# Re-timing of the first tile, the prologue's last weight chunks and the final tile across ScalarE, VectorE and TensorE, with the low-rank projection split into a high and a low pass

A Trainium2 kernel in raw Bass, reviewed for correctness before it was run.

## The reference

~~~python
import numpy as np
import jax
import jax.numpy as jnp
def _softmax(x, axis=-1):
    return jax.nn.softmax(x, axis=axis)
def _gelu(x):
    return jax.nn.gelu(x, approximate=True)
def _silu(x):
    return jax.nn.silu(x)
def _sigmoid(x):
    return jax.nn.sigmoid(x)
def _layernorm(x, axis=-1, eps=1e-05):
    m = jnp.mean(x, axis=axis, keepdims=True)
    v = jnp.var(x, axis=axis, keepdims=True)
    return (x - m) / jnp.sqrt(v + eps)
def _scatter_add(tgt, idx, src, axis=0):
    return tgt.at[idx].add(src)
def _segment_sum(src, seg, n):
    return jax.ops.segment_sum(src, seg, n)
kernel_name = 'mk_flamingo_gated_d1_seqx_r8_e96fe5'
def setup_inputs(seed: int=0):
    np.random.seed(seed)
    _w = jnp.asarray
    def _rec_inputs():
        import jax
        import jax.numpy as jnp
        _rk = jax.random.key(seed)
        x = -0.0003929 + 0.9999 * jax.random.normal(jax.random.fold_in(_rk, 1), (16, 64, 512), jnp.float32)
        _lenS = 64 - jax.random.randint(jax.random.fold_in(_rk, 7), (16,), 0, max(1, 64 // 4) + 1, jnp.int32)
        _lenS2 = 64 - jax.random.randint(jax.random.fold_in(_rk, 8), (16,), 0, max(1, 64 // 4) + 1, jnp.int32)
        _ctx_1024P = jax.random.normal(jax.random.fold_in(_rk, 11), (16, 16, 128), jnp.float32)
        _ctx_1024c = jax.random.dirichlet(jax.random.fold_in(_rk, 511), 0.3 * jnp.ones((16,), jnp.float32), (16, 64))
        _ctx_1024t = jnp.einsum('bsk,bkd->bsd', _ctx_1024c, _ctx_1024P)
        _ctx_1024t = _ctx_1024t * jax.lax.rsqrt(jnp.mean(jnp.square(_ctx_1024t)) + 1e-12) * 0.953939
        ctx_1024 = -1.39393e-06 + 0.999914 * (_ctx_1024t + 0.3 * jax.random.normal(jax.random.fold_in(_rk, 611), (16, 64, 128), jnp.float32))
        _g = jax.random.normal(jax.random.fold_in(_rk, 9001), (2, 1), jnp.float32)
        _g = jnp.sign(_g) * jnp.maximum(jnp.abs(_g), 1.0) + (_g == 0) * 1.0
        g_xattn = _g[0]
        g_ffn = _g[1]
        return (x, ctx_1024, g_xattn, g_ffn)
    x, ctx_1024, g_xattn, g_ffn = _rec_inputs()
    def _L0_xattn_setup():
        import jax, jax.numpy as jnp
        import numpy as np
        import math
        DIM_V = 64
        key = jax.random.key(seed)
        k1, k2, k3, k4, k5, k6 = jax.random.split(key, 6)
        B, C, N, M = (8, DIM_V, 512, 128)
        pcd_up = jax.random.normal(k1, (B, C, N), dtype=jnp.float32)
        pcd_down = jax.random.normal(k2, (B, C, M), dtype=jnp.float32)
        s = 1.0 / math.sqrt(C)
        Wq = jax.random.normal(k3, (C, C), dtype=jnp.float32) * s
        Wk = jax.random.normal(k4, (C, C), dtype=jnp.float32) * s
        Wv = jax.random.normal(k5, (C, C), dtype=jnp.float32) * s
        Wskip = jax.random.normal(k6, (C, C), dtype=jnp.float32) * s
        return {'pcd_up': pcd_up, 'pcd_down': pcd_down, 'Wq': Wq, 'Wk': Wk, 'Wv': Wv, 'Wskip': Wskip}
    _L0_xattn_all = _L0_xattn_setup()
    _L0_xattn_in = {k: v for k, v in _L0_xattn_all.items() if k in ('Wq', 'Wk', 'Wv', 'Wskip')}
    del _L0_xattn_all
    def _L0_ffn_setup():
        import jax, jax.numpy as jnp
        import numpy as np
        DIM = 512
        INTER = 1792
        SPARSITY = 32
        RANK = 16
        key = jax.random.key(seed)
        ks = jax.random.split(key, 5)
        B, T = (32, 1)
        x = jax.random.normal(ks[0], (B, T, DIM), dtype=jnp.float32)
        c1_w = jax.random.normal(ks[1], (RANK, DIM), dtype=jnp.float32) * (1.0 / np.sqrt(DIM))
        c2_w = jax.random.normal(ks[2], (INTER, RANK), dtype=jnp.float32) * (1.0 / np.sqrt(RANK))
        w1 = jax.random.normal(ks[3], (INTER, DIM), dtype=jnp.float32) * (1.0 / np.sqrt(DIM))
        w2t = jax.random.normal(ks[4], (INTER, DIM), dtype=jnp.float32) * (1.0 / np.sqrt(INTER))
        return {'x': x, 'c1_w': c1_w, 'c2_w': c2_w, 'w1': w1, 'w2t': w2t}
    _L0_ffn_all = _L0_ffn_setup()
    _L0_ffn_in = {k: v for k, v in _L0_ffn_all.items() if k in ('c1_w', 'c2_w', 'w1', 'w2t')}
    del _L0_ffn_all
    return {'x': x, 'ctx_1024': ctx_1024, 'g_xattn': g_xattn, 'g_ffn': g_ffn, 'L0_xattn_Wq': _L0_xattn_in['Wq'], 'L0_xattn_Wk': _L0_xattn_in['Wk'], 'L0_xattn_Wv': _L0_xattn_in['Wv'], 'L0_xattn_Wskip': _L0_xattn_in['Wskip'], 'L0_ffn_c1_w': _L0_ffn_in['c1_w'], 'L0_ffn_c2_w': _L0_ffn_in['c2_w'], 'L0_ffn_w1': _L0_ffn_in['w1'], 'L0_ffn_w2t': _L0_ffn_in['w2t']}
def reference(x, ctx_1024, g_xattn, g_ffn, L0_xattn_Wq, L0_xattn_Wk, L0_xattn_Wv, L0_xattn_Wskip, L0_ffn_c1_w, L0_ffn_c2_w, L0_ffn_w1, L0_ffn_w2t):
    import jax
    import jax.numpy as jnp
    def _L0_xattn_ref(pcd_up, pcd_down, Wq, Wk, Wv, Wskip):
        import jax, jax.numpy as jnp
        import numpy as np
        import math
        DIM_V = 64
        q = jnp.einsum('oc,bcn->bon', Wq, pcd_up)
        k = jnp.einsum('oc,bcm->bom', Wk, pcd_down)
        v = jnp.einsum('oc,bcm->bom', Wv, pcd_down)
        C = q.shape[1]
        scale = jnp.sqrt(jnp.asarray(C, dtype=q.dtype))
        energy = jnp.einsum('bcn,bcm->bnm', q, k) / scale
        attention = jax.nn.softmax(energy, axis=-1)
        x = jnp.einsum('bnm,bcm->bcn', attention, v)
        skip = jnp.einsum('oc,bcn->bon', Wskip, pcd_up)
        return skip + x
    def _L0_ffn_ref(x, c1_w, c2_w, w1, w2t):
        import jax, jax.numpy as jnp
        import numpy as np
        DIM = 512
        INTER = 1792
        SPARSITY = 32
        RANK = 16
        B, T, M = x.shape
        xf = x.reshape(B * T, M)
        inter = xf @ c1_w.T @ c2_w.T
        n_blocks = INTER // SPARSITY
        blk = inter.reshape(B * T, n_blocks, SPARSITY)
        idx = jnp.argmax(blk, axis=-1) + jnp.arange(0, INTER, SPARSITY)
        w1_g = w1[idx]
        w2_g = w2t[idx]
        h = jax.nn.relu(jnp.einsum('bkm,bm->bk', w1_g, xf))
        out = jnp.einsum('bk,bkm->bm', h, w2_g)
        return out.reshape(B, T, M)
    x = x + jnp.tanh(g_xattn[0]) * _L0_xattn_ref(_layernorm(x, axis=-1), ctx_1024, L0_xattn_Wq, L0_xattn_Wk, L0_xattn_Wv, L0_xattn_Wskip)
    x = x + jnp.tanh(g_ffn[0]) * _L0_ffn_ref(_layernorm(x, axis=-1), L0_ffn_c1_w, L0_ffn_c2_w, L0_ffn_w1, L0_ffn_w2t)
    return x
_drawn_inputs = setup_inputs
def setup_inputs(seed=0):
    import zlib
    import numpy as np
    out = dict(_drawn_inputs(seed))
    spreads = {}
    factors = {}
    for name, (base, spread) in spreads.items():
        noise = np.random.default_rng([zlib.crc32(name.encode()), seed]).standard_normal(out[name].shape)
        drawn = base * np.exp(spread * noise) if base else spread * noise
        out[name] = jnp.asarray(drawn.astype(out[name].dtype))
    for name, factor in factors.items():
        out[name] = (out[name] * factor).astype(out[name].dtype)
    return out
~~~

## The kernel before

This version passed the check below.

Parts that the change does not touch are left out, as marked.

~~~python
import concourse.bass as bass
from concourse import mybir
from contextlib import ExitStack
def flamingo_gated_layer(
    nc: bass.Bass,
    x: bass.AP,
    ctx: bass.AP,
    g_xattn: bass.AP,
    g_ffn: bass.AP,
    Wq: bass.AP,
    Wk: bass.AP,
    Wv: bass.AP,
    Wskip: bass.AP,
    c1_w: bass.AP,
    c2_w: bass.AP,
    w1: bass.AP,
    w2t: bass.AP,
    out: bass.AP,
):
    f32 = mybir.dt.float32
    f32r = mybir.dt.float32r
    bf16 = mybir.dt.bfloat16
    ALU = mybir.AluOpType
    ACT = mybir.ActivationFunctionType
    AX = mybir.AxisListType
    P = 128
    B, C, N = x.shape
    M = ctx.shape[2]
    R = c1_w.shape[0]
    F = w1.shape[0]
    BLK = 32
    TILES = B * C // P
    PAIR = P // C
    ND = N // P
    NF = F // P
    GF = 4
    GROUPS = [(g, min(GF, NF - g)) for g in range(0, NF, GF)]
    NG = len(GROUPS)
    GW = GF * P
    EPS = 1e-5
# ... lines 41 to 50 left out
    with stack:
        def sb(name, shape, dt=f32):
            return stack.enter_context(nc.sbuf_tensor(name, shape, dt))
        def bank(name):
            return stack.enter_context(nc.psum_tensor(name, [P, 512], f32))
        def sem(name):
            return stack.enter_context(nc.semaphore(name))
        w1T_hi = sb("w1T_hi", [P, ND, F], f32r)
        w1T_lo = sb("w1T_lo", [P, ND, F], f32r)
        w2_hi = sb("w2_hi", [P, NF, N], f32r)
        w2_lo = sb("w2_lo", [P, NF, N], f32r)
        c2T = sb("c2T", [P, F], f32r)
        c1T_parts = sb("c1T_parts", [P, ND, 2, P // 2 // R, R], f32r)
        G_hi = sb("G_hi", [P, P], f32r)
        G_lo = sb("G_lo", [P, P], f32r)
# ... lines 66 to 76 left out
        W_bd = sb("W_bd", [P, 4, P])
        c2_raw = sb("c2_raw", [P, NF, R])
        w2_stage = sb("w2_stage", [P, W2_SLOTS, N])
        rows = sb("rows", [P, TILES, N])
# ... lines 81 to 105 left out
        xf = sb("xf", [P, N])
        xfT_hi = sb("xfT_hi", [P, ND, P], f32r)
        xfT_lo = sb("xfT_lo", [P, ND, P], f32r)
        t_parts = sb("t_parts", [P, P], f32r)
        blk_max = sb("blk_max", [P, GW // BLK])
# ... lines 111 to 116 left out
        w1_stage = [rows[:, 2 + n, :] for n in range(TILES - 2)] + [h[:, n, :] for n in range(2)]
        c2_parts = w2_hi[:, NF // 2:, :].rearrange("p a b -> p (a b)")[:, 0:NF * P].rearrange("p (k a s r) -> p k a s r", a=P // 2 // R, s=2, r=R)
        inter_ps = [bank("inter0"), bank("inter1")]
        H_ps = [bank("H0"), bank("H1")]
        turn_ps = bank("turn")
# ... lines 122 to 192 left out
        xf_turned = sem("xf_turned")
        xfT_hi_ready = sem("xfT_hi_ready")
        xfT_lo_ready = sem("xfT_lo_ready")
        t_done = sem("t_done")
        t_hi_ready = sem("t_hi_ready")
# ... lines 198 to 212 left out
        CONSTS = 8
        def xf_bank(t):
            return att_ps[0] if isinstance(t, int) and t == 0 else H_ps[0]
        def v_ps(t):
            return ffn_ps[:, 0:M] if isinstance(t, int) and t == 0 else att_ps[0][:, M:2 * M]
        def h_turn_bank(t, g):
            if isinstance(t, int) and t == TILES - 1:
                return [turn_ps, att_ps[0], att_ps[1], turn_ps][g]
            return turn_ps
# ... lines 222 to 229 left out
        def three_passes(ps, lhs_hi, lhs_lo, rhs_hi, rhs_lo, start=True, stop=True):
            nc.tensor.matmul(ps, lhs_hi, rhs_hi, start=start, stop=False)
            nc.tensor.matmul(ps, lhs_hi, rhs_lo, start=False, stop=False)
            return nc.tensor.matmul(ps, lhs_lo, rhs_hi, start=False, stop=stop)
        c1_turned_rep = inter_ps[0][:, 0:ND * R].rearrange("p (d r) -> p d r", r=R).unsqueeze(2).to_broadcast([P, ND, P // 2 // R, R])
        block = stack.enter_context(nc.Block())
        @block.sync
        def _(sp):
            sp.dma_start(rows[:, 0, :], x_rows[:, 0, :]).then_inc(s_x[0], 16)
            for n, w in enumerate((Wk, Wq, Wv, Wskip)):
                sp.dma_start(W_in[:, n, :], w).then_inc(s_KQ if n < 2 else s_VS, 16)
                if n == 1:
                    sp.dma_start(ctx_all[:, 0, :], ctx_rows[:, 0, :]).then_inc(s_ctx[0], 16)
# ... lines 243 to 266 left out
            load_w2(4, 6)
            load_w1(11, NF)
            load_w2(6, 8)
            load_w2(8, NF)
            sp.wait_ge(w1_turned, NF)
            sp.dma_start(rows[:, 2:, :], x_rows[:, 2:, :]).then_inc(s_x[2], 16)
            with sp.Fori(0, TILES) as t:
# ... lines 274 to 277 left out
        def _(pool):
# ... lines 279 to 317 left out
            def w2_low(k0, k1):
                for k in range(k0, k1):
                    if k < W2_POOL:
                        pool.wait_ge(s_w2[k], 16)
                        nc.gpsimd.tensor_copy(w2_hi[:, k, :], w2_stage[:, k, :]).then_inc(w2_pool_hi_ready, 1)
                        pool.wait_ge(w2_pool_hi_ready, k + 1)
                    else:
                        pool.wait_ge(w2_hi_ready, k - W2_POOL + 1)
                    nc.gpsimd.tensor_tensor(w2_lo[:, k, :], w2_stage[:, k % W2_SLOTS, :], w2_hi[:, k, :].bitcast(f32),
# ... lines 327 to 333 left out
            pool.wait_ge(s_c2, 16)
            nc.gpsimd.tensor_copy(c2_parts[:, :, :, 0, :], c2_raw[:].unsqueeze(2).to_broadcast([P, NF, P // 2 // R, R])
                                  ).then_inc(c2_parts_ready, 1)
            pool.wait_ge(c2_parts_ready, 1)
            nc.gpsimd.tensor_tensor(c2_parts[:, :, :, 1, :], c2_raw[:].unsqueeze(2).to_broadcast([P, NF, P // 2 // R, R]),
                                    c2_parts[:, :, :, 0, :].bitcast(f32), ALU.subtract).then_inc(c2_parts_ready, 1)
            w2_low(0, W2_POOL)
            rstd2_step(0)
            def body(t):
# ... lines 343 to 352 left out
                if isinstance(t, int):
                    w2_low(12, NF)
            body(0)
            with pool.Fori(1, TILES - 1) as t:
                body(t)
        @block.scalar
        def _(act):
            def mean(t):
                nc.scalar.activation(centred[:], at_tile(rows, t), ACT.Copy, accum_out=x_sum[:]).then_inc(x_sum_ready, 1)
                ctx_high(t)
            def centre(t):
                act.wait_ge(neg_mean_ready, t)
                nc.scalar.activation(centred[:], centred[:], ACT.Identity, bias=neg_mean[:]).then_inc(centred_ready, 1)
# ... lines 366 to 384 left out
            def AV_high(t):
                act.wait_ge(AV_done, t + 1)
                A_high()
                v_high(t)
            def exps(t):
                for half in range(2):
                    act.wait_ge(neg_max_ready, t * 2 + half + 1)
# ... lines 392 to 399 left out
                    last.then_inc(exp_ready, 1)
            def PT_high(t):
                for half in range(2):
                    act.wait_ge(probs_turned, t * 2 + half + 1)
                    nc.scalar.activation(flat2(PT_hi[:, half, :, :]), att_ps[half][:], ACT.Copy).then_inc(PT_hi_ready, 1)
            def xfT_high(t):
                act.wait_ge(xf_turned, t + 1)
                nc.scalar.activation(flat(xfT_hi), xf_bank(t)[:], ACT.Copy).then_inc(xfT_hi_ready, 1)
            def t_high(t):
                act.wait_ge(t_done, t + 1)
                nc.scalar.activation(t_parts[:], inter_ps[0][:, 0:P], ACT.Copy).then_inc(t_hi_ready, 1)
            def hT_high(t, g):
                w = GROUPS[g][1] * P
                act.wait_ge(h_turned, t * NG + g + 1)
                nc.scalar.activation(hT_hi[:, g % 2, 0:w], h_turn_bank(t, g)[:, 0:w], ACT.Relu).then_inc(hT_hi_ready, 1)
            def w1_high(k0, k1):
                for k in range(k0, k1):
                    act.wait_ge(w1_turned, k + 1)
                    nc.scalar.activation(w1T_hi[:, :, k * P:(k + 1) * P], chunks(w1_banks[k]), ACT.Copy).then_inc(w1_hi_ready, 1)
            def w2_high(k0, k1):
                for k in range(k0, k1):
                    slot = k % W2_SLOTS
                    act.wait_ge(s_w2[slot], 16 * (k // W2_SLOTS + 1))
                    nc.scalar.activation(w2_hi[:, k, :], w2_stage[:, slot, :], ACT.Copy).then_inc(w2_hi_ready, 1)
            act.wait_ge(consts_ready, 2)
            nc.scalar.activation(tanh_g[:, 0:1], eps[:], ACT.Tanh).then_inc(tanh_ready, 1)
            ctx_high(0)
            act.wait_ge(wprod_ready, 1)
            nc.scalar.activation(G_hi[:], H_ps[0][:, 0:P], ACT.Copy, scale=float(C) ** -0.5).then_inc(whi_ready, 1)
            act.wait_ge(up_ready, 1)
            nc.scalar.activation(up_hi[:], up[:], ACT.Copy).then_inc(up_hi_ready, 1)
            act.wait_ge(consts_ready, CONSTS)
            act.wait_ge(A0_done, 1)
            A_high().then_inc(A0_hi_ready, 1)
            act.wait_ge(wprod_ready, 2)
            nc.scalar.activation(flat(WT_hi), H_ps[1][:, 0:2 * P], ACT.Copy).then_inc(whi_ready, 1)
            def c2_copy(g):
                k0, n = GROUPS[g]
                act.wait_ge(c2_turned, g + 1)
                nc.scalar.activation(c2T[:, k0 * P:(k0 + n) * P], inter_ps[g % 2][:, 0:n * P], ACT.Copy).then_inc(c2_ready, 1)
            w1_high(0, 1)
            exps(0)
            act.wait_ge(AV_done, 1)
            v_high(0)
            w1_high(1, 2)
            act.wait_ge(c1_turned, 1)
            nc.scalar.activation(c1T_parts[:, :, 0, :, :], c1_turned_rep, ACT.Copy).then_inc(c1_hi_ready, 1)
            w1_high(2, 4)
            PT_high(0)
            w1_high(4, 6)
            w2_high(W2_POOL, 4)
            act.wait_ge(s_g, 16 * 2)
            act.wait_ge(tanh_ready, 1)
            nc.scalar.activation(tanh_g[:], gates[:], ACT.Tanh).then_inc(tanh_ready, 1)
            c2_copy(0)
            c2_copy(1)
            w1_high(6, 9)
            act.wait_ge(s_x[1], 16)
            mean(1)
            w1_high(9, 10)
            xfT_high(0)
            w1_high(10, 11)
            centre(1)
            w1_high(11, 12)
            c2_copy(2)
            c2_copy(3)
            w1_high(12, NF)
            t_high(0)
            norm1(1)
            def body(t):
                first_tile = isinstance(t, int)
                if not first_tile:
                    mean(t + 1)
                    centre(t + 1)
                    norm1(t + 1)
                AV_high(t + 1)
                if first_tile:
                    w2_high(4, 6)
                hT_high(t, 0)
                if first_tile:
                    w2_high(6, 8)
                hT_high(t, 1)
                exps(t + 1)
                if first_tile:
                    w2_high(8, 10)
                PT_high(t + 1)
                hT_high(t, 2)
                if first_tile:
                    w2_high(10, 13)
                hT_high(t, 3)
                xfT_high(t + 1)
                if first_tile:
                    w2_high(13, NF)
                t_high(t + 1)
            body(0)
            act.wait_ge(s_x[2], 16)
            with act.Fori(1, TILES - 1) as t:
                body(t)
            for g in range(NG):
                hT_high(TILES - 1, g)
        @block.vector
        def _(dve):
            nc.vector.memset(c1_in[:], 0.0).then_inc(c1_zeroed, 1)
            nc.vector.memset(doubling[:], 2.0).then_inc(consts2_ready, 1)
            dve.wait_ge(consts2_ready, 1)
            nc.vector.memset(doubling[:].rearrange("p (b i) -> p b i", i=BLK)[:, :, 0:1], 0.0).then_inc(consts2_ready, 1)
            def A_low():
                for b in range(PAIR):
                    rs, cs = slice(b * C, (b + 1) * C), slice(b * M, (b + 1) * M)
                    last = nc.vector.tensor_tensor(A_lo[rs, cs], att_ps[0][rs, 0:M], A_hi[rs, cs].bitcast(f32), ALU.subtract)
                return last
            def v_low(t):
                nc.vector.tensor_tensor(v_lo[:, 0:2 * PAIR:PAIR + 1, :], v_ps(t).rearrange("p (b c) -> p b c", b=PAIR),
                                        v_hi[:, 0:2 * PAIR:PAIR + 1, :].bitcast(f32), ALU.subtract).then_inc(AV_lo_ready, 1)
            def AV_low(t):
                dve.wait_ge(AV_hi_ready, t + 1)
                A_low()
                v_low(t)
            def row_max(t, half):
                w = ND * PAIR // 2
                dve.wait_ge(energy_done, t * 2 + half + 1)
                nc.vector.tensor_reduce(neg_max[:, half * w:(half + 1) * w],
                                        att_ps[half][:].rearrange("p (k m) -> p k m", m=M), AX.X, ALU.max,
                                        negate=True).then_inc(neg_max_ready, 1)
            def inv_sums(t, half):
                w = ND * PAIR // 2
                dve.wait_ge(exp_ready, t * 2 + half + 1)
                nc.vector.reciprocal(inv_sum[:, half * w:(half + 1) * w], row_sum[:, half * w:(half + 1) * w]
                                     ).then_inc(inv_sum_ready, 1)
            def PT_low(t):
                for half in range(2):
                    dve.wait_ge(PT_hi_ready, t * 2 + half + 1)
                    nc.vector.tensor_tensor(flat2(PT_lo[:, half, :, :]), att_ps[half][:], flat2(PT_hi[:, half, :, :]).bitcast(f32),
                                            ALU.subtract).then_inc(PT_lo_ready, 1)
            def x2_step(t):
                dve.wait_ge(xattn_done, t + 1)
                nc.vector.scalar_tensor_tensor(at_tile(rows, t), att_ps[0][:], tanh_g[:, 0:1], at_tile(rows, t),
                                               ALU.mult, ALU.add).then_inc(x2_ready, 1)
                dve.wait_ge(consts2_ready, 2)
                dve.wait_ge(x2_ready, t + 1)
                nc.vector.bn_stats(stats2[:], at_tile(rows, t)).then_inc(stats2_ready, 1)
                dve.wait_ge(consts2_ready, 2)
                dve.wait_ge(stats2_ready, t + 1)
                nc.vector.bn_aggr(mv2[:], stats2[:]).then_inc(mv2_ready, 1)
# ... lines 544 to 546 left out
            def xfT_low(t):
                dve.wait_ge(xfT_hi_ready, t + 1)
                nc.vector.tensor_tensor(flat(xfT_lo), xf_bank(t)[:], flat(xfT_hi).bitcast(f32), ALU.subtract).then_inc(xfT_lo_ready, 1)
            def t_low(t):
                dve.wait_ge(t_hi_ready, t + 1)
                for rs in (slice(P // 4, P // 2), slice(3 * P // 4, P)):
                    last = nc.vector.tensor_tensor(t_parts[rs, :], inter_ps[0][rs, 0:P], t_parts[rs, :].bitcast(f32), ALU.subtract)
                last.then_inc(t_ready, 1)
            def w1_low(k0, k1):
                for k in range(k0, k1):
                    ks = slice(k * P, (k + 1) * P)
                    dve.wait_ge(w1_hi_ready, k + 1)
                    nc.vector.tensor_tensor(w1T_lo[:, :, ks], chunks(w1_banks[k]), w1T_hi[:, :, ks].bitcast(f32), ALU.subtract
                                            ).then_inc(w1_lo_ready, 1)
            def choose(t, g):
                find_max(t, g)
                scan(t, g)
            def find_max(t, g):
                w = GROUPS[g][1] * P
                n = t * NG + g
                dve.wait_ge(inter_done, n + 1)
                blocks = inter_ps[g % 2][:, 0:w].rearrange("p (b i) -> p b i", i=BLK)
                nc.vector.tensor_reduce(blk_max[:, 0:w // BLK], blocks, AX.X, ALU.max).then_inc(blk_max_ready, 1)
                dve.wait_ge(blk_max_ready, n + 1)
                nc.vector.tensor_tensor(is_max[:, 0:w].rearrange("p (b i) -> p b i", i=BLK), blocks,
                                        blk_max[:, 0:w // BLK].unsqueeze(2).to_broadcast([P, w // BLK, BLK]),
                                        ALU.is_equal).then_inc(is_max_ready, 1)
            def scan(t, g):
                w = GROUPS[g][1] * P
                n = t * NG + g
                dve.wait_ge(is_max_ready, n + 1)
                nc.vector.tensor_tensor_scan(first[:, g % 2, 0:w], doubling[:, 0:w], is_max[:, 0:w], 0.0,
                                             ALU.mult, ALU.add).then_inc(first_ready, 1)
            def mask(t, g):
                w = GROUPS[g][1] * P
                n = t * NG + g
                dve.wait_ge(H_done, n + 1)
                dve.wait_ge(first_ready, n + 1)
                nc.vector.scalar_tensor_tensor(h[:, g % 2, 0:w], first[:, g % 2, 0:w], 1.0, H_ps[g % 2][:, 0:w],
                                               ALU.is_equal, ALU.mult).then_inc(h_ready, 1)
            def hT_low(t, g):
                w = GROUPS[g][1] * P
                dve.wait_ge(hT_hi_ready, t * NG + g + 1)
                nc.vector.scalar_tensor_tensor(hT_lo[:, g % 2, 0:w], h_turn_bank(t, g)[:, 0:w], 0.0, hT_hi[:, g % 2, 0:w].bitcast(f32),
                                               ALU.max, ALU.subtract).then_inc(hT_lo_ready, 1)
            def result(t):
                dve.wait_ge(ffn_done, t + 1)
                nc.vector.scalar_tensor_tensor(at_tile(rows, t), ffn_ps[:], tanh_g[:, 1:2], at_tile(rows, t),
                                               ALU.mult, ALU.add).then_inc(out_ready, 1)
            nc.vector.memset(W_bd[:], 0.0).then_inc(consts2_ready, 1)
            dve.wait_ge(consts2_ready, 3)
            dve.wait_ge(s_x[0], 16)
            nc.vector.bn_stats(stats2[:], rows[:, 0, :]).then_inc(x0_stats_ready, 1)
            def W_copy(n):
                for b in range(PAIR):
                    last = nc.vector.tensor_copy(W_bd[b * C:(b + 1) * C, n:n + 2, b * C:(b + 1) * C], W_in[:, n:n + 2, :])
                last.then_inc(W_bd_ready, 1)
            dve.wait_ge(x0_stats_ready, 1)
            nc.vector.bn_aggr(mv2[:], stats2[:]).then_inc(x0_mv_ready, 1)
            dve.wait_ge(s_KQ, 16 * 2)
            W_copy(0)
            dve.wait_ge(rstd1_ready, 1)
            nc.vector.tensor_scalar(up[:], rows[:, 0, :], mv2[:, 0:1], rstd1[:], ALU.subtract, ALU.mult).then_inc(up_ready, 1)
            dve.wait_ge(whi_ready, 1)
            nc.vector.scalar_tensor_tensor(G_lo[:], H_ps[0][:, 0:P], float(C) ** -0.5, G_hi[:].bitcast(f32),
                                           ALU.mult, ALU.subtract).then_inc(wlo_ready, 1)
            dve.wait_ge(s_VS, 16 * 2)
            W_copy(2)
            dve.wait_ge(up_ready, 1)
            dve.wait_ge(up_hi_ready, 1)
            nc.vector.tensor_tensor(up_lo[:], up[:], up_hi[:].bitcast(f32), ALU.subtract).then_inc(up_lo_ready, 1)
            dve.wait_ge(consts_ready, CONSTS)
            dve.wait_ge(A0_hi_ready, 1)
            A_low().then_inc(A0_lo_ready, 1)
            dve.wait_ge(whi_ready, 2)
            nc.vector.tensor_tensor(flat(WT_lo), H_ps[1][:, 0:2 * P], flat(WT_hi).bitcast(f32), ALU.subtract).then_inc(wlo_ready, 1)
            w1_low(0, 1)
            row_max(0, 0)
            row_max(0, 1)
            for half in range(2):
                inv_sums(0, half)
                js = slice(half * ND // 2, (half + 1) * ND // 2)
                cols = slice(half * ND * PAIR // 2, (half + 1) * ND * PAIR // 2)
                pr = probs[:, js, :, :].rearrange("p j b m -> p (j b) m")
                dve.wait_ge(inv_sum_ready, half + 1)
                nc.vector.tensor_tensor(pr, pr, inv_sum[:, cols].unsqueeze(2).to_broadcast([P, ND * PAIR // 2, M]),
                                        ALU.mult).then_inc(probs_ready, 1)
            dve.wait_ge(c1_hi_ready, 1)
            nc.vector.tensor_tensor(c1T_parts[:, :, 1, :, :], c1_turned_rep, c1T_parts[:, :, 0, :, :].bitcast(f32),
                                    ALU.subtract).then_inc(c1_lo_ready, 1)
            dve.wait_ge(AV_hi_ready, 1)
            v_low(0)
            w1_low(1, 4)
            PT_low(0)
            w1_low(4, 6)
            dve.wait_ge(tanh_ready, 2)
            x2_step(0)
            w1_low(6, 7)
            xf_step(0)
            w1_low(7, 8)
            xfT_low(0)
            w1_low(8, NF)
            t_low(0)
            def body(t):
                first_tile = isinstance(t, int)
                find_max(t, 0)
                if first_tile:
                    AV_low(t + 1)
                scan(t, 0)
                if not first_tile:
                    result(t - 1)
                mask(t, 0)
                find_max(t, 1)
                if not first_tile:
                    AV_low(t + 1)
                hT_low(t, 0)
                scan(t, 1)
                mask(t, 1)
                row_max(t + 1, 0)
                row_max(t + 1, 1)
                hT_low(t, 1)
                find_max(t, 2)
                inv_sums(t + 1, 0)
                scan(t, 2)
                inv_sums(t + 1, 1)
                find_max(t, 3)
                mask(t, 2)
                scan(t, 3)
                PT_low(t + 1)
                hT_low(t, 2)
                mask(t, 3)
                x2_step(t + 1)
                xf_step(t + 1)
                hT_low(t, 3)
                xfT_low(t + 1)
                t_low(t + 1)
            body(0)
            with dve.Fori(1, TILES - 1) as t:
                body(t)
            t = TILES - 1
            choose(t, 0)
            result(t - 1)
            choose(t, 1)
            for g in range(NG):
                mask(t, g)
                hT_low(t, g)
                if g + 2 < NG:
                    choose(t, g + 2)
            result(t)
        @block.tensor
        def _(pe):
            def A():
                return three_passes(att_ps[0][:, 0:M], G_hi[:], G_lo[:], ctx_hi[:], ctx_lo[:])
            def v(t):
                three_passes(v_ps(t), ctx_hi[:], ctx_lo[:], WT_hi[:, 0, :], WT_lo[:, 0, :]).then_inc(AV_done, 1)
            def AV(t):
                pe.wait_ge(ctx_lo_ready, t + 1)
                wait_past(pe, x2_ready, t)
                A()
                v(t)
            def energy(t):
                if isinstance(t, int) and t == 0:
                    pe.wait_ge(A0_lo_ready, 1)
                else:
                    pe.wait_ge(AV_lo_ready, t + 1)
                pe.wait_ge(up_lo_ready, t + 1)
                for j in range(ND):
                    js = slice(j * P, (j + 1) * P)
                    cs = slice(j % 2 * PAIR * M, (j % 2 + 1) * PAIR * M)
                    last = three_passes(att_ps[j // 2][:, cs], up_hi[:, js], up_lo[:, js], A_hi[:], A_lo[:])
                    if j % 2:
                        last.then_inc(energy_done, 1)
            def turn_probs(t):
                for half in range(2):
                    pe.wait_ge(probs_ready, t * 2 + half + 1)
                    for b in range(PAIR):
                        for jj in range(ND // 2):
                            at = (b * ND // 2 + jj) * P
                            last = nc.tensor.transpose(att_ps[half][:, at:at + P], probs[:, half * ND // 2 + jj, b, :], ident[:])
                    last.then_inc(probs_turned, 1)
            def xattn(t):
                if isinstance(t, int) and t == 0:
                    pe.wait_ge(AV_lo_ready, 1)
                pe.wait_ge(PT_lo_ready, t * 2 + 1)
                three_passes(att_ps[0][:], WT_hi[:, 1, :], WT_lo[:, 1, :], up_hi[:], up_lo[:], True, False)
                pe.wait_ge(PT_lo_ready, t * 2 + 2)
                for b in range(PAIR):
                    vs = slice(PAIR * b, PAIR * (b + 1))
                    last = three_passes(att_ps[0][:], flat2(v_hi[:, vs, :]), flat2(v_lo[:, vs, :]), PT_hi[:, :, b, :], PT_lo[:, :, b, :],
                                        False, b == PAIR - 1)
                last.then_inc(xattn_done, 1)
            def turn_xf(t):
                pe.wait_ge(xf_ready, t + 1)
                for d in range(ND):
                    last = nc.tensor.transpose(xf_bank(t)[:, d * P:(d + 1) * P], xf[:, d * P:(d + 1) * P], ident[:])
                last.then_inc(xf_turned, 1)
            def low_rank(t):
                pe.wait_ge(xfT_lo_ready, t + 1)
                for d in range(ND):
                    c1 = c1T_parts[:, d, :, :, :].rearrange("p a b r -> p (a b r)")
                    nc.tensor.matmul(inter_ps[0][:, 0:P], c1, xfT_hi[:, d, :], start=d == 0, stop=False)
                    last = nc.tensor.matmul(inter_ps[0][:, 0:P], c1, xfT_lo[:, d, :], start=False, stop=d == ND - 1)
                last.then_inc(t_done, 1)
            def inter(t, g):
                k0, n = GROUPS[g]
                if g == 0:
                    pe.wait_ge(t_ready, t + 1)
                if g >= 2:
                    pe.wait_ge(is_max_ready, t * NG + g - 1)
                nc.tensor.matmul(inter_ps[g % 2][:, 0:n * P], t_parts[:], c2T[:, k0 * P:(k0 + n) * P],
                                 start=True, stop=True).then_inc(inter_done, 1)
            def H(t, g, part=None):
                k0, n = GROUPS[g]
                fs = slice(k0 * P, (k0 + n) * P)
                ps = H_ps[g % 2][:, 0:n * P]
                if g >= 2:
                    pe.wait_ge(h_ready, t * NG + g - 1)
                if part != 1:
                    for d in range(ND):
                        nc.tensor.matmul(ps, xfT_hi[:, d, :], w1T_hi[:, d, fs], start=d == 0, stop=False)
                        nc.tensor.matmul(ps, xfT_hi[:, d, :], w1T_lo[:, d, fs], start=False, stop=False)
                if part != 0:
                    for d in range(ND):
                        last = nc.tensor.matmul(ps, xfT_lo[:, d, :], w1T_hi[:, d, fs], start=False, stop=d == ND - 1)
                    last.then_inc(H_done, 1)
            def turn_h(t, g):
                pe.wait_ge(h_ready, t * NG + g + 1)
                if g >= 1 and h_turn_bank(t, g) is h_turn_bank(t, g - 1):
                    pe.wait_ge(hT_lo_ready, t * NG + g)
                for k in range(GROUPS[g][1]):
                    ks = slice(k * P, (k + 1) * P)
                    last = nc.tensor.transpose(h_turn_bank(t, g)[:, ks], h[:, g % 2, ks], ident[:])
                last.then_inc(h_turned, 1)
            def down(t, g, part=None):
                k0, n = GROUPS[g]
                ks = range(n) if part is None else range(part * n // 2, (part + 1) * n // 2)
                if ks[0] == 0:
                    pe.wait_ge(hT_lo_ready, t * NG + g + 1)
                    pe.wait_ge(w2_lo_ready, k0 + n)
                for k in ks:
                    fs = slice(k * P, (k + 1) * P)
                    last = three_passes(ffn_ps[:], hT_hi[:, g % 2, fs], hT_lo[:, g % 2, fs], w2_hi[:, k0 + k, :], w2_lo[:, k0 + k, :],
                                        k0 + k == 0, k0 + k == NF - 1)
                if k0 + ks[-1] == NF - 1:
                    last.then_inc(ffn_done, 1)
            def turn_w1(k0, k1):
                for k in range(k0, k1):
                    slot = k % W1_SLOTS
                    pe.wait_ge(s_w1[slot], 16 * (k // W1_SLOTS + 1))
                    before = [j for j in range(k) if w1_banks[j] is w1_banks[k]]
                    if before:
                        pe.wait_ge(w1_lo_ready, before[-1] + 1)
                    for d in range(ND):
                        last = nc.tensor.transpose(w1_banks[k][:, d * P:(d + 1) * P], w1_stage[slot][:, d * P:(d + 1) * P], ident[:])
                    last.then_inc(w1_turned, 1)
            pe.wait_ge(ident_ready, 1)
            pe.wait_ge(W_bd_ready, 1)
            nc.tensor.matmul(H_ps[0][:, 0:P], W_bd[:, 0, :], W_bd[:, 1, :], start=True, stop=True).then_inc(wprod_ready, 1)
            pe.wait_ge(ctx_lo_ready, 1)
            pe.wait_ge(wlo_ready, 1)
            A().then_inc(A0_done, 1)
            pe.wait_ge(W_bd_ready, 2)
            for n in range(2):
                last = nc.tensor.transpose(H_ps[1][:, n * P:(n + 1) * P], W_bd[:, 2 + n, :], ident[:])
            last.then_inc(wprod_ready, 1)
            turn_w1(0, 1)
            energy(0)
            pe.wait_ge(wlo_ready, 2)
            v(0)
            def turn_c1():
                pe.wait_ge(s_c1, 16)
                for d in range(ND):
                    last = nc.tensor.matmul(inter_ps[0][:, d * R:(d + 1) * R], c1_in[:, d * P:(d + 1) * P], ident[:, 0:R], start=True, stop=True)
                last.then_inc(c1_turned, 1)
            def turn_c2(g):
                k0, n = GROUPS[g]
                if g == 0:
                    pe.wait_ge(c2_parts_ready, 2)
                    pe.wait_ge(c1_lo_ready, 1)
                if g >= 2:
                    pe.wait_ge(c2_ready, g - 1)
                for k in range(n):
                    last = nc.tensor.transpose(inter_ps[g % 2][:, k * P:(k + 1) * P],
                                               c2_parts[:, k0 + k, :, :, :].rearrange("p a s r -> p (a s r)").bitcast(f32), ident[:])
                last.then_inc(c2_turned, 1)
            turn_w1(1, 2)
            turn_c1()
            turn_w1(2, 4)
            turn_probs(0)
            turn_w1(4, 6)
            turn_c2(0)
            turn_c2(1)
            xattn(0)
            turn_w1(6, 11)
            turn_xf(0)
            turn_c2(2)
            turn_c2(3)
            turn_w1(11, 12)
            pe.wait_ge(w1_lo_ready, 7)
            pe.wait_ge(xfT_hi_ready, 1)
            H(0, 0, 0)
            turn_w1(12, NF)
            pe.wait_ge(c1_lo_ready, 1)
            pe.wait_ge(c2_ready, NG)
            low_rank(0)
            H(0, 0, 1)
            def body(t):
                first_tile = isinstance(t, int)
                inter(t, 0)
                inter(t, 1)
                if not first_tile:
                    H(t, 0)
                AV(t + 1)
                if first_tile:
                    pe.wait_ge(w1_lo_ready, NF)
                    H(t, 1)
                inter(t, 2)
                turn_h(t, 0)
                if not first_tile:
                    H(t, 1)
                energy(t + 1)
                if first_tile:
                    down(t, 0)
                    turn_h(t, 1)
                    inter(t, 3)
                else:
                    turn_h(t, 1)
                    inter(t, 3)
                    down(t, 0)
                H(t, 2)
                turn_probs(t + 1)
                turn_h(t, 2)
                H(t, 3)
                xattn(t + 1)
                down(t, 1)
                turn_h(t, 3)
                down(t, 2, 0)
                turn_xf(t + 1)
                down(t, 2, 1)
                low_rank(t + 1)
                down(t, 3)
            body(0)
            with pe.Fori(1, TILES - 1) as t:
                body(t)
            t = TILES - 1
            inter(t, 0)
            inter(t, 1)
            H(t, 0)
            H(t, 1)
            turn_h(t, 0)
            inter(t, 2)
            H(t, 2)
            turn_h(t, 1)
            inter(t, 3)
            down(t, 0)
            H(t, 3)
            turn_h(t, 2)
            down(t, 1)
            turn_h(t, 3)
            down(t, 2)
            down(t, 3)
_INS = ['x', 'ctx_1024', 'g_xattn', 'g_ffn', 'L0_xattn_Wq', 'L0_xattn_Wk', 'L0_xattn_Wv', 'L0_xattn_Wskip',
        'L0_ffn_c1_w', 'L0_ffn_c2_w', 'L0_ffn_w1', 'L0_ffn_w2t']
def kernel(**inputs):
    import numpy as np
    import concourse.bacc as bacc
    from concourse.bass_utils import run_bass_kernel_spmd
    nc = bacc.Bacc("TRN2", target_bir_lowering=False, num_devices=1)
    arrays, args = {}, []
    for name in _INS:
        a = np.ascontiguousarray(inputs[name])
        arrays[f"in_{name}"] = a
        args.append(nc.dram_tensor(f"in_{name}", a.shape, mybir.dt.from_np(a.dtype), kind="ExternalInput").ap())
    x = arrays["in_x"]
    args.append(nc.dram_tensor("out", x.shape, mybir.dt.from_np(x.dtype), kind="ExternalOutput").ap())
# ... lines 922 to 925 left out
~~~

## The change

The change shortens the path from the first tile's normalised activations to its block selection. `low_rank` starts on `xfT_hi` while `xfT_lo` is still being made, and `t_high(0)`/`t_low(0)` go ahead of the last two `w1` chunks. In the first tile the next tile's attention maxima and exponentials move ahead of part of the FFN work, and `AV(t + 1)` goes ahead of `inter(t, 1)`. In the last tile each mask is issued as soon as its group has been chosen.

~~~diff
--- before.py
+++ after.py
@@ -457,15 +457,14 @@
             act.wait_ge(s_x[1], 16)
             mean(1)
             w1_high(9, 10)
             xfT_high(0)
-            w1_high(10, 11)
-            centre(1)
-            w1_high(11, 12)
+            w1_high(10, 12)
             c2_copy(2)
             c2_copy(3)
+            centre(1)
+            t_high(0)
             w1_high(12, NF)
-            t_high(0)
             norm1(1)
             def body(t):
                 first_tile = isinstance(t, int)
                 if not first_tile:
@@ -477,10 +476,14 @@
                     w2_high(4, 6)
                 hT_high(t, 0)
                 if first_tile:
                     w2_high(6, 8)
-                hT_high(t, 1)
-                exps(t + 1)
+                if first_tile:
+                    exps(t + 1)
+                    hT_high(t, 1)
+                else:
+                    hT_high(t, 1)
+                    exps(t + 1)
                 if first_tile:
                     w2_high(8, 10)
                 PT_high(t + 1)
                 hT_high(t, 2)
@@ -644,10 +647,11 @@
             w1_low(6, 7)
             xf_step(0)
             w1_low(7, 8)
             xfT_low(0)
-            w1_low(8, NF)
+            w1_low(8, 12)
             t_low(0)
+            w1_low(12, NF)
             def body(t):
                 first_tile = isinstance(t, int)
                 find_max(t, 0)
                 if first_tile:
@@ -659,17 +663,28 @@
                 find_max(t, 1)
                 if not first_tile:
                     AV_low(t + 1)
                 hT_low(t, 0)
-                scan(t, 1)
-                mask(t, 1)
-                row_max(t + 1, 0)
-                row_max(t + 1, 1)
-                hT_low(t, 1)
-                find_max(t, 2)
-                inv_sums(t + 1, 0)
-                scan(t, 2)
-                inv_sums(t + 1, 1)
+                if first_tile:
+                    row_max(t + 1, 0)
+                    row_max(t + 1, 1)
+                    scan(t, 1)
+                    mask(t, 1)
+                    inv_sums(t + 1, 0)
+                    find_max(t, 2)
+                    inv_sums(t + 1, 1)
+                    hT_low(t, 1)
+                    scan(t, 2)
+                else:
+                    scan(t, 1)
+                    mask(t, 1)
+                    row_max(t + 1, 0)
+                    row_max(t + 1, 1)
+                    hT_low(t, 1)
+                    find_max(t, 2)
+                    inv_sums(t + 1, 0)
+                    scan(t, 2)
+                    inv_sums(t + 1, 1)
                 find_max(t, 3)
                 mask(t, 2)
                 scan(t, 3)
                 PT_low(t + 1)
@@ -685,14 +700,19 @@
                 body(t)
             t = TILES - 1
             choose(t, 0)
             result(t - 1)
+            mask(t, 0)
             choose(t, 1)
-            for g in range(NG):
-                mask(t, g)
-                hT_low(t, g)
-                if g + 2 < NG:
-                    choose(t, g + 2)
+            mask(t, 1)
+            hT_low(t, 0)
+            choose(t, 2)
+            mask(t, 2)
+            hT_low(t, 1)
+            choose(t, 3)
+            mask(t, 3)
+            hT_low(t, 2)
+            hT_low(t, 3)
             result(t)
         @block.tensor
         def _(pe):
             def A():
@@ -740,13 +760,14 @@
                 for d in range(ND):
                     last = nc.tensor.transpose(xf_bank(t)[:, d * P:(d + 1) * P], xf[:, d * P:(d + 1) * P], ident[:])
                 last.then_inc(xf_turned, 1)
             def low_rank(t):
-                pe.wait_ge(xfT_lo_ready, t + 1)
-                for d in range(ND):
-                    c1 = c1T_parts[:, d, :, :, :].rearrange("p a b r -> p (a b r)")
-                    nc.tensor.matmul(inter_ps[0][:, 0:P], c1, xfT_hi[:, d, :], start=d == 0, stop=False)
-                    last = nc.tensor.matmul(inter_ps[0][:, 0:P], c1, xfT_lo[:, d, :], start=False, stop=d == ND - 1)
+                for part, (xfT, xfT_ready) in enumerate(((xfT_hi, xfT_hi_ready), (xfT_lo, xfT_lo_ready))):
+                    pe.wait_ge(xfT_ready, t + 1)
+                    for d in range(ND):
+                        c1 = c1T_parts[:, d, :, :, :].rearrange("p a b r -> p (a b r)")
+                        last = nc.tensor.matmul(inter_ps[0][:, 0:P], c1, xfT[:, d, :], start=part == 0 and d == 0,
+                                                stop=part == 1 and d == ND - 1)
                 last.then_inc(t_done, 1)
             def inter(t, g):
                 k0, n = GROUPS[g]
                 if g == 0:
@@ -844,20 +865,20 @@
             turn_w1(11, 12)
             pe.wait_ge(w1_lo_ready, 7)
             pe.wait_ge(xfT_hi_ready, 1)
             H(0, 0, 0)
-            turn_w1(12, NF)
             pe.wait_ge(c1_lo_ready, 1)
             pe.wait_ge(c2_ready, NG)
             low_rank(0)
+            turn_w1(12, NF)
             H(0, 0, 1)
             def body(t):
                 first_tile = isinstance(t, int)
                 inter(t, 0)
-                inter(t, 1)
                 if not first_tile:
                     H(t, 0)
                 AV(t + 1)
+                inter(t, 1)
                 if first_tile:
                     pe.wait_ge(w1_lo_ready, NF)
                     H(t, 1)
                 inter(t, 2)
~~~

## The check

The check is the build for the chip, then a run in the instruction-level simulator with its race detector on. The run must end, and the outputs must be finite and agree with the reference within bounds. The ways it can end:

A. it passes
B. a data race: two accesses to the same memory (SBUF, PSUM or DRAM) that nothing orders, a PSUM bank conflict among them
C. a semaphore race: a wait that different increments can meet, or an increment or clear that is not ordered with a wait and can change what the wait sees
D. deadlock or hang: instructions wait on each other for ever, whether the build finds the cycle, the simulator stops, or the run times out
E. NaN or inf turns up in an output or on the way
F. wrong values: finite, but they differ from the reference by more than the check allows
G. a read of memory that was never written or still holds another tile's data, or an access out of bounds
H. the build refuses the kernel: no space, an operand or instruction that the hardware rules do not allow, or a check of the builder such as low-precision accumulation
I. the chip stops the program with an error

## The review, before the run

Sizes: TILES=8, NF=14, NG=4, with groups of 4, 4, 4 and 2 chunks.

**`low_rank` with the early wait.** The first write to `inter_ps[0]` now waits only for `xfT_hi_ready`.
- For t+1 ≥ 1 the last reader of that bank is `find_max(t, 2)`. TensorE has already passed `turn_h(t, 3)` (`h_ready` t·4+4), and VectorE runs `mask(t, 3)` after `find_max(t, 2)`.
- For tile 0 the last reader is `c2_copy(2)`, covered by `pe.wait_ge(c2_ready, NG)`.
- Meanwhile VectorE reads `H_ps[0]`, or `att_ps[0]` for tile 0, so the banks differ.
- The flags give one start and one stop over eight matmuls. Only fp32 summation order changes.

**`t_low(0)` before `w1_low(12, NF)`.** This place deserves the least trust. Formerly `t_ready` ≥ 1 implied that every `w1_low` was done; now it implies only chunks 0 to 11.
- Before `pe.wait_ge(w1_lo_ready, NF)`, TensorE writes `inter_ps[0]`, `att_ps[0]` (`AV(1)`) and `inter_ps[1]`. None of these may hold chunk 12 or 13.
- `w1_banks` is not shown, but the passing version limits it. It turned chunk 12 before waiting for `c2_ready` NG or `xfT_lo_ready`, so an inter bank would have raced `c2_copy`, and `att_ps[0]` would have raced `xfT_low(0)`.
- An earlier `w1` use of `att_ps[0]`, which would add a `before` wait, would itself have raced `x2_step(0)` or `xfT_low(0)`.
- `H_ps[1]`, `turn_ps`, `ffn_ps` and `att_ps[1]` are next written after the explicit wait.

**Prologue cycles.** `low_rank(0)` needs `c2_copy(3)` and `xfT_low(0)`. `t_high(0)` needs `t_done`, and `w1_low(12)` needs `w1_high(12)` after that. `turn_w1(12, NF)` needs at most `w1_lo_ready` 13. No loop closes.

`centre(1)` now follows `w1_high(10, 12)`, which needs chunk 11. SP loads chunk 11 after `load_w2(4, 6)`. A cycle would need GpSimd to wait on `centred` before freeing those `w2` slots. `w2_low(0, W2_POOL)` precedes its body, so this is closed if W2_POOL covers the first two slots. That value is not shown.

**First-tile body.** `row_max(1, ·)` needs `energy(1)`, which needs `h_ready` 1 (through `turn_h(0, 0)`), `AV_lo_ready` 2 and `up_lo_ready` 2. None comes from the delayed `mask(0, 1)`. `exps(1)` needs only `neg_max_ready` 3 and 4. `hT_high(0, 1)` needs `h_turned` 2, from `mask(0, 1)` and `down(0, 0)`. `inv_sums` needs `exp_ready`, and ScalarE now supplies it earlier.

Buffers: `is_max` is scanned before each following `find_max`. `first` slot 0 is rewritten by `scan(0, 2)` after `mask(0, 0)`. `h` slot 0 is rewritten after `hT_low(0, 0)` and slot 1 after `hT_low(0, 1)`. `turn_h(0, 2)` still waits for `hT_lo_ready` 2.

**`inter(t, 1)` after `AV(t + 1)`.** `inter_ps[1]` was last read by `find_max(t-1, 3)`, before `t_low(t)`, and `inter(t, 0)` waits on `t_ready`. For tile 0, `c2_ready` 4 covers it. `AV` waits on `ctx_lo_ready` and `x2_ready`, neither of which needs `find_max(t, 1)`. `inter_done` still rises in group order.

**Last tile (t=7).** `mask(7, 1)` needs `H_done` 30; `H(7, 1)` has no VectorE wait. `mask(7, 2)` needs `H(7, 2)`, which waits for `h_ready` 29. `mask(7, 3)` needs `H(7, 3)`, which waits for `h_ready` 30, after `down(7, 0)` with `hT_lo_ready` 29. `h` slots 0 and 1 are rewritten only after `hT_low(7, 0)` and `hT_low(7, 1)`. `turn_h(7, 3)` reuses `turn_ps` after `down(7, 0)` waited for its reader.

**Other checks.** `t_parts` is rewritten after `t_done`, behind all `inter(t, ·)`. `xfT_hi` is rewritten only after `turn_xf`, behind `H(t, 3)`. The loop waits add one symbolic wait of a form already in use. Summation order could flip a near-tied argmax, but that changes one block in one row.

Chances: A 0.88, B 0.04, C 0.01, D 0.04, E 0.003, F 0.015, G 0.004, H 0.006, I 0.002.

Forecast: A

## The result

The version passed the check.

## An earlier try

An earlier version of this change failed with a data race:

~~~text
PsumBankConflict: PSUM bank conflict (core 0): Activation READ(inter0) and the earlier PE WRITE(inter0) both use PSUM bank 0, partitions 0-31, and nothing orders them: the earlier instruction is PE instruction #120 and engine Activation is only synchronized with PE instructions through #108. Two engines may not access one 2048-byte PSUM bank within the same 32-partition quadrant at the same time, reads included and whether or not their bytes overlap (here partitions 0-127 on PE and 0-127 on Activation): the bank is one single-ported RAM per partition and the hardware does not arbitrate. On trn2 the NEFF runs to completion and NRT reports TRAINIUM_NC_ERROR_TYPE_PSUM_COLLISION (NRT_EXEC_COMPLETED_WITH_ERR, code 1004), a colliding read can return corrupted data and a colliding Activation or DVE write is mostly dropped; measured for every pairing of a PE write, an Activation read or write and a DVE read or write in one block, clean across quadrants and across banks. Order the two with a semaphore wait, or put them on different banks. (neuron-cc's scheduler fences such pairs, in a pass concourse does not run; Tile serializes the accesses to each PSUM bank.)
[cut]
~~~

From that version to this one:

~~~diff
--- before.py
+++ after.py
@@ -861,25 +861,24 @@
             turn_w1(6, 11)
             turn_xf(0)
             turn_c2(2)
             turn_c2(3)
             turn_w1(11, 12)
             pe.wait_ge(w1_lo_ready, 7)
             pe.wait_ge(xfT_hi_ready, 1)
             H(0, 0, 0)
             pe.wait_ge(c1_lo_ready, 1)
+            pe.wait_ge(c2_ready, NG)
             low_rank(0)
             turn_w1(12, NF)
             H(0, 0, 1)
             def body(t):
                 first_tile = isinstance(t, int)
-                if first_tile:
-                    pe.wait_ge(c2_ready, NG)
                 inter(t, 0)
                 if not first_tile:
                     H(t, 0)
                 AV(t + 1)
                 inter(t, 1)
                 if first_tile:
                     pe.wait_ge(w1_lo_ready, NF)
                     H(t, 1)
                 inter(t, 2)
~~~

## Which parts matter

Each of these was run through the same check:

- the change without its part at lines 461 to 467 (from `w1_high(10, 11)`) of the kernel before: passed the check
- the change without its part at lines 481 to 650 (from `hT_high(t, 1)`) of the kernel before: passed the check
- the change without its part at lines 744 to 748 (from `pe.wait_ge(xfT_lo_ready, t + 1)`) of the kernel before: passed the check

## Why

**`low_rank(0)` into `inter_ps[0]`.** This is the place the runs decide. ScalarE's `c2_copy(2)` reads `inter_ps[0]`, since group 2 uses `inter_ps[g % 2]`. `low_rank(0)` then writes the same bank. In ScalarE's order `c2_copy(2)` comes after `xfT_high(0)`, so `xfT_hi_ready` says nothing about that read. `w1_lo_ready` 7 and `c1_lo_ready` 1 do not cover it either.

The line that orders the two is `pe.wait_ge(c2_ready, NG)` directly before `low_rank(0)`. The earlier try had this wait only at the head of `body`, before `inter(t, 0)`. The tool then reported `Activation READ(inter0)` against `PE WRITE(inter0)` with nothing ordering them. The diff between the two versions shows only that wait moving, and the version with it moved passed.

The report names no function. Counting TensorE's matmuls and transposes from 1, #108 is the last transpose of `turn_w1(11, 12)`, which ScalarE awaits shortly before `c2_copy(2)`, and #120 is the last `xfT_hi` matmul of `low_rank(0)`. So the read is that of `c2_copy(2)`, and ScalarE's other reads of the bank are ruled out. The copy of `c1_turned_rep` is covered by `c1_lo_ready` 1. `c2_copy(0)` is awaited by `turn_c2(2)` through `c2_ready` 1. `t_high(0)` waits for `t_done`, which `low_rank(0)` itself raises.

**Later trips of `low_rank`.** The bank's last reader is `find_max(t, 2)`, which VectorE runs before `mask(t, 3)`. TensorE passes `turn_h(t, 3)`, with `pe.wait_ge(h_ready, t * NG + g + 1)`, before `low_rank(t + 1)`. The second pass still waits for `xfT_lo_ready`. Before `AV(1)` overwrites `att_ps[0]`, that wait also orders it after `xfT_low(0)`, which reads that bank for tile 0. Putting `low_rank` back to its old form passed too, so the split is not needed for correctness.

**`t_low(0)` ahead of `w1_low(12, NF)`.** `t_ready` 1 no longer implies that chunks 12 and 13 are finished. Their data is protected by `pe.wait_ge(w1_lo_ready, NF)` before `H(0, 1)`. `H(0, 0)` reads only chunks 0 to 3. The writes between the `t_ready` wait in `inter(0, 0)` and that wait go to the two inter banks and `att_ps[0]`; `H(0, 0, 1)` before them continues the sum that `H(0, 0, 0)` opened in `H_ps[0]` before chunk 12 was turned. The full version passed with the race detector on, so no unordered access to a pending chunk was found there. Dropping that wait would let `H(0, 1)` write `H_ps[1]` before chunks 12 and 13 are finished, a conflict if one of them was turned into that bank. `H(0, 3)`'s read of `w1T_lo` would still be ordered, because it waits for `h_ready` 2 and VectorE runs `w1_low(12, NF)` before those masks (not run).

**ScalarE's prologue order.** With the old order restored, `t_high(0)` stands after `w1_high(12, NF)`, while VectorE still runs `t_low(0)` before `w1_low(12, NF)`. That run passed. If chunk 13 shared a bank with chunk 12, `turn_w1` would wait for `w1_lo_ready` 13 behind `t_low(0)`. `t_low(0)` would wait for `t_high(0)`, and `t_high(0)` for `w1_turned` 14. The pass therefore implies that the two chunks use different banks.

**First-tile body.** ScalarE runs `exps(1)` before `hT_high(0, 1)`. VectorE must therefore not place `hT_low(0, 1)` ahead of `row_max(1, ·)`, and it does not. With that slip, `hT_low(0, 1)` would wait for ScalarE while `exps(1)` waited for the maxima behind it (not run). With ScalarE's old body order and the new VectorE body the kernel passed; that run (lines 481 to 650) also put VectorE's prologue back to `w1_low(8, NF)` before `t_low(0)`.

**Last tile.** `h` has two slots. `mask(7, 2)` follows `hT_low(7, 0)` and `mask(7, 3)` follows `hT_low(7, 1)`. Each `hT_low` waits for `hT_hi_ready`, which follows the transpose of that slot. Each of these masks also waits for `H_done` of its group, and TensorE runs `H(7, 2)` after `turn_h(7, 0)` and `H(7, 3)` after `turn_h(7, 1)`, so that wait too orders the overwrite after TensorE's read of the slot.

**Not settled.** No run left out VectorE's body, the last-tile order or the move of `inter(t, 1)`. `w1_banks` and `W2_POOL` are in lines left out above.

## On a chip

The simulator's pass rests on its ordering model. The Trainium skill's page "PSUM — Partial Sum Buffer" says that on hardware a bank collision ends with status 1004 and can return wrong data, and nothing shown ran this kernel on a chip. Whether the new order is any faster is also open, since no timing is shown.

## The review in hindsight

The forecast was right. The deciding step was "For tile 0 the last reader is `c2_copy(2)`, covered by `pe.wait_ge(c2_ready, NG)`." The earlier try failed when that wait stood after `low_rank(0)`, and the move of that wait is the only difference shown between it and the version that passed.

The review ranked `t_low(0)` before `w1_low(12, NF)` as the place deserving least trust. It closed that place by reasoning back from the passing version, because `w1_banks` was not shown. The outcome agrees, and the run with ScalarE's old prologue order adds that chunks 12 and 13 are on different banks.

The real weakness is emphasis. The bank handover at `low_rank(0)` got one sentence. The review did not say that `xfT_hi_ready` is raised before `c2_copy(2)` in ScalarE's order, which is why the wait cannot move any later. The `centre(1)` argument was left conditional on `W2_POOL`; the pass closes it for this kernel.

## What to carry to other kernels

When a PSUM bank passes from one use to the next, find the last reader of the old use and check that the wait covering it stands before the first write of the new use. A wait on the new writer's input does not cover that reader if the input's signal is raised earlier in the reader's own engine order. The Trainium skill's PSUM page says two engines must not touch one bank and quadrant at once, reads included, so a semaphore guard has to go by bank and quadrant.
